# A change to a kernel

A Trainium2 kernel in raw Bass. Each change is traced through the code before it is run; then its result is given, and at the end why.

## The inputs

From the reference program:

~~~python
kernel_name = 'mk_gnn_preln_d2_gnn_r8_7c22e3'
_drawn_inputs = setup_inputs
def setup_inputs(seed: int=0):
    np.random.seed(seed)
    _w = jnp.asarray
    def _rec_inputs():
        import jax
        import jax.numpy as jnp
        _gk = jax.random.key(seed)
        x = -6.415e-05 + 1 * jax.random.normal(jax.random.fold_in(_gk, 1), (6250, 512), jnp.float32)
        _s = jax.random.randint(jax.random.fold_in(_gk, 2), (50000,), 0, 6250, jnp.int32)
        _d = jax.random.randint(jax.random.fold_in(_gk, 3), (50000,), 0, 6250, jnp.int32)
        _loop = jnp.arange(6250, dtype=jnp.int32)
        src = jnp.concatenate([_s, _d, _loop])
        dst = jnp.concatenate([_d, _s, _loop])
        _o = jnp.argsort(dst, stable=True)
        src = src[_o]
        dst = dst[_o]
        edge_weight = jax.random.uniform(jax.random.fold_in(_gk, 13), (106250,), jnp.float32, 0.0, 0.999994)
        return (x, src, dst, edge_weight)
    x, src, dst, edge_weight = _rec_inputs()
    def _L0_gnn_setup():
        import jax, jax.numpy as jnp
        import numpy as np
        N_NODES = 2500
        N_EDGES = 20000
        N_IN = 512
        N_OUT = 512
        key = jax.random.key(seed)
        k1, k2, k3, k4, k5 = jax.random.split(key, 5)
        x = jax.random.normal(k1, (N_NODES, N_IN), dtype=jnp.float32)
        vals = jax.random.uniform(k2, (N_EDGES,), dtype=jnp.float32)
        bound = 1.0 / np.sqrt(N_IN)
        weight = jax.random.uniform(k3, (N_OUT, N_IN), minval=-bound, maxval=bound, dtype=jnp.float32)
        row = jax.random.randint(k4, (N_EDGES,), 0, N_NODES, dtype=jnp.int32)
        col = jax.random.randint(k5, (N_EDGES,), 0, N_NODES, dtype=jnp.int32)
        return {'x': x, 'vals': vals, 'weight': weight, 'row': row, 'col': col}
    _L0_gnn_all = _L0_gnn_setup()
    _L0_gnn_in = {k: v for k, v in _L0_gnn_all.items() if k in ('weight',)}
    del _L0_gnn_all
    def _L1_gnn_setup():
        import jax, jax.numpy as jnp
        import numpy as np
        N_NODES = 6250
        D_IN = 512
        D_OUT = 512
        N_EDGES = 50000
        key = jax.random.key(seed)
        k1, k2, k3, k4 = jax.random.split(key, 4)
        features = jax.random.normal(k1, (N_NODES, D_IN), dtype=jnp.float32)
        limit = float(np.sqrt(6.0 / (D_IN + D_OUT)))
        weight = jax.random.uniform(k2, (D_IN, D_OUT), dtype=jnp.float32, minval=-limit, maxval=limit)
        edge_index = jax.random.randint(k3, (2, N_EDGES), 0, N_NODES, dtype=jnp.int64)
        edge_vals = jax.random.uniform(k4, (N_EDGES,), dtype=jnp.float32)
        return {'features': features, 'weight': weight, 'edge_vals': edge_vals, 'edge_index': edge_index}
    _L1_gnn_all = _L1_gnn_setup()
    _L1_gnn_in = {k: v for k, v in _L1_gnn_all.items() if k in ('weight',)}
    del _L1_gnn_all
    return {'x': x, 'src': src, 'dst': dst, 'edge_weight': edge_weight, 'L0_gnn_weight': _L0_gnn_in['weight'], 'L1_gnn_weight': _L1_gnn_in['weight']}
def setup_inputs(seed=0):
    import zlib
    import numpy as np
    out = dict(_drawn_inputs(seed))
    spreads = {}
    factors = {}
    for name, (base, spread) in spreads.items():
        noise = np.random.default_rng([zlib.crc32(name.encode()), seed]).standard_normal(out[name].shape)
        drawn = base * np.exp(spread * noise) if base else spread * noise
        out[name] = jnp.asarray(drawn.astype(out[name].dtype))
    for name, factor in factors.items():
        out[name] = (out[name] * factor).astype(out[name].dtype)
    return out
~~~

## The kernel

This version passes the check below. Parts that the changes do not touch are left out, as marked.

~~~python
from contextlib import ExitStack
import concourse.bass as bass
from concourse import mybir
from concourse.alu_op_type import AluOpType as ALU
F32 = mybir.dt.float32
F16 = mybir.dt.float16
I32 = mybir.dt.int32
ACT = mybir.ActivationFunctionType
AX = mybir.AxisListType
DVE = mybir.EngineType.DVE
P = 128
NODES = 6250
D = 512
KB = D // P
EDGES = 106250
EPS = 1e-5
TILES = -(-NODES // P)
LAST = NODES - (TILES - 1) * P
EP = 125
EC = EDGES // EP
BC = 50
BLOCKS = EC // BC
GC = 10
GROUPS = BC // GC
BT = 2
SLOT_GROUP = (0, 2)
EARLY = 16
COUNTING = 6
UNIT_LOG = 2
UNIT = 1 << UNIT_LOG
REC = 2
CHUNK_STARTS = 400
UCOLS = -(-(-(-(EP * BC) // UNIT) + TILES) // P)
COLS = UCOLS * UNIT
BLOCK_UNITS = UCOLS * P
CHUNK_UNITS_LOG = 7 - UNIT_LOG
CHUNK_UNITS = 1 << CHUNK_UNITS_LOG
MAX_UNITS = (EDGES + (UNIT - 1) * BLOCKS * TILES) // UNIT
U = 12
H = 3
PARTS = U // H
CHUNKS = -(-((MAX_UNITS + TILES * (CHUNK_UNITS - 1)) // CHUNK_UNITS) // U) * U
PASSES = CHUNKS // U
SPAN = 18
USE_AT = 11
PART_AT = (2, 6, 9, 13)
TAIL_PART_AT = (1, 2, 3, 4)
BODY = 2 * SPAN
BODIES = CHUNKS // BODY - 1
TAIL = 2 * H
SPREAD_CHUNKS = BODIES * BODY + TAIL
TCHUNKS = -(-CHUNKS // P) * P
SPILL = CHUNKS * CHUNK_UNITS
OH = BC * TILES
ZW = OH // 2
ZR = 5
UROW = UNIT * REC
TABLE_ROWS = 3 * ZW * P // UROW
TW = TILES + 1
MASKS = 6
assert EP * EC == EDGES and BLOCKS * BC == EC and GROUPS * GC == BC
assert EARLY + BT * BLOCKS == TILES + 1 and EARLY % 4 == 0 and 2 * COUNTING + 4 <= BLOCKS
assert EP * BC // UNIT + TILES <= 2048
assert BODY % U == 0 and SPAN == 6 * H and PARTS == 4 and 2 * BODIES + 1 == TILES and SPREAD_CHUNKS <= CHUNKS
assert OH % 2 == 0 and ZW % ZR == 0 and SPILL + BLOCKS * BLOCK_UNITS <= TABLE_ROWS
assert EP * BC + TILES * (UNIT - 1) <= BLOCK_UNITS * UNIT and TCHUNKS * CHUNK_UNITS <= TABLE_ROWS
def build_gnn(nc, x, src, dst, edge_weight, w0, w1, out):
    with ExitStack() as ctx:
        def sb(name, shape, dt):
            return ctx.enter_context(nc.sbuf_tensor(name, shape, dt))
        def bcast(ap, axis, n):
            shape = list(ap.shape)
            shape.insert(axis, n)
            return ap.unsqueeze(axis).to_broadcast(shape)
        def sem(name):
            return ctx.enter_context(nc.semaphore(name))
        table = nc.dram_tensor("sorted_units", [TABLE_ROWS, UROW], F32).ap()
        support = [nc.dram_tensor(f"support{n}", [NODES, D], F32).ap() for n in range(2)]
        x1_dram = nc.dram_tensor("x1", [NODES, D], F32).ap()
        col_count_dram = nc.dram_tensor("group_counts", [BLOCKS * GROUPS, GC * TILES], F16).ap()
        chunk_tile_dram = nc.dram_tensor("chunk_tile", [1, TCHUNKS], I32).ap()
        acc = sb("acc", [P, TILES * D], F32)
        onehot = acc[0:EP, 0:BLOCKS * OH // 2].bitcast(F16)
        row_ring = sb("row_ring", [P, U * D], F32)
        rows = [row_ring[:, j * D:(j + 1) * D] for j in range(U)]
        carved = [0]
        def carve(partitions, shape, dt):
            size = 1
            for n in shape:
                size *= n
            at, carved[0] = carved[0], carved[0] + size
            assert carved[0] <= U * D
            ap = row_ring[0:partitions, at:at + size]
            if dt != F32:
                ap = ap.bitcast(dt)
            if len(shape) == 2:
                ap = ap.rearrange("p (a b) -> p a b", a=shape[0])
            if len(shape) == 3:
                ap = ap.rearrange("p (a b c) -> p a b c", a=shape[0], b=shape[1])
            return ap
        work = sb("work", [P, 2 * GC * (P + COLS + REC * COLS)], F32)
        unit_mask = [work[:, u * BLOCKS * TILES:(u + 1) * BLOCKS * TILES].rearrange("p (b t) -> p b t", b=BLOCKS)
                     for u in range(MASKS)]
        group_count = work[0:BLOCKS * GROUPS, 0:GC * TILES // 2].bitcast(F16)
        start_term, after_term = [
            work[0:TILES, u * BLOCKS * TW // 2:(u + 1) * BLOCKS * TW // 2].bitcast(F16)
            .rearrange("p (b t) -> p b t", b=BLOCKS) for u in range(2)]
        before_term = work[0:TILES, BLOCKS * TW:2 * BLOCKS * TW].rearrange("p (b t) -> p b t", b=BLOCKS)
        sel = work[:, 0:U * P].rearrange("p (j m) -> p j m", j=U)
        perm_row = [work[0:EP, h * GC * P:(h + 1) * GC * P].rearrange("p (k m) -> p k m", k=GC)
                    for h in range(2)]
        perm_col = [work[0:EP, 2 * GC * P + h * GC * COLS:2 * GC * P + (h + 1) * GC * COLS]
                    .rearrange("p (k m) -> p k m", k=GC) for h in range(2)]
        perm_val = [work[0:EP, 2 * GC * (P + COLS) + h * GC * REC * COLS:2 * GC * (P + COLS) + (h + 1) * GC * REC * COLS]
                    .rearrange("p (k v m) -> p k v m", k=GC, v=REC) for h in range(2)]
        row_index = sb("row_index", [P, TCHUNKS], I32)
        local_row = sb("local_row", [P, TCHUNKS], F32)
        weight = sb("weight", [P, TCHUNKS], F32)
        chunk_tile = sb("chunk_tile_sb", [1, TCHUNKS], I32)
        staged_index = sb("staged_index", [P, U], I32)
        wt = [sb(f"wt{n}", [P, KB, D], F32) for n in range(2)]
        xin = [sb(f"xin{j}", [P, D], F32) for j in range(4)]
        hid = [sb(f"hid{j}", [P, D], F32) for j in range(2)]
        hidt = [sb(f"hidt{j}", [P, D], F32) for j in range(2)]
        sup = [sb(f"sup{j}", [P, D], F32) for j in range(2)]
        stats = sb("stats", [P, 4, 6], F32)
        mv = sb("mv", [P, 4, 2], F32)
        std = sb("std", [P, 4, 1], F32)
        rstd = sb("rstd", [P, 4, 1], F32)
        nmr = sb("nmr", [P, 4, 1], F32)
        edge_src = carve(EP, [EC], I32)
        edge_dst = carve(EP, [EC], I32)
        edge_w = carve(EP, [EC], F32)
        edge_loc = carve(EP, [EC], I32)
        edge_tile = edge_loc.bitcast(F32)
        edge_pack = edge_src.bitcast(F32)
        place = sb("place", [EP, BC], F32)
        place_i = sb("place_i", [EP, BC], I32)
        prow_i = sb("prow_i", [EP, BC], I32)
        pcol_i = sb("pcol_i", [EP, BC], I32)
        prow = [sb(f"prow{h}", [EP, BC], F32) for h in range(2)]
        pcol = [sb(f"pcol{h}", [EP, BC], F32) for h in range(2)]
        ranked = [carve(EP, [GC, TILES], F32) for h in range(2)]
        col_count = sb("col_count", [P, BLOCKS, TW], F16)
        units_i = sb("units_i", [TILES, BLOCKS], I32)
        units_f = sb("units_f", [TILES, BLOCKS], F32)
        units_to = sb("units_to", [TILES, BLOCKS], F32)
        units_before = sb("units_before", [TILES, BLOCKS], F32)
        chunks_i = sb("chunks_i", [TILES, 1], I32)
        chunks_f = sb("chunks_f", [TILES, 1], F32)
        unit_start = weight[:, 0:BLOCKS * TW].rearrange("p (b t) -> p b t", b=BLOCKS)
        unit_shift = local_row[:, 0:BLOCKS * TW].rearrange("p (b t) -> p b t", b=BLOCKS)
        shift_step = carve(P, [BLOCKS, TILES], F32)
        unit_dest = sb("unit_dest", [P, BLOCKS, UCOLS], F32)
        unit_dest_i = sb("unit_dest_i", [P, BLOCKS * UCOLS], I32)
        chunk_mask = carve(P, [TCHUNKS // P, TILES], F32)
        chunk_start = sb("chunk_start", [P, TILES], F32)
        chunk_tile_f = sb("chunk_tile_f", [P, TCHUNKS // P], F32)
        chunk_tile_i = sb("chunk_tile_i", [P, TCHUNKS // P], I32)
        unit_out = [sb(f"unit_out{h}", [P, UCOLS * UNIT, REC], F32) for h in range(2)]
        dest_now = [sb(f"dest_now{h}", [P, UCOLS], I32) for h in range(2)]
        chunk_rows = [rows[g if g < 4 else g + U - 8][:, 0:P * REC] for g in range(TCHUNKS // P)]
        pack_i = xin[0][:].bitcast(I32)
        loc_i = xin[1][:].bitcast(I32)
        wload = [[hid[0], hid[1], hidt[0], hidt[1]][q] for q in range(KB)]
        iota = sb("iota", [P, P], F32)
        unit_id = sb("unit_id", [P, UCOLS], F32)
        chunk_id = sb("chunk_id", [P, TCHUNKS // P], F32)
        spill = sb("spill", [P, BLOCKS], F32)
        before = sb("before", [EP, EP], F16)
        pick = sb("pick", [EP, 2 * P - 1], F16)
        col_before = sb("col_before", [P, BC], F16)
        ones16 = sb("ones16", [P, 1], F16)
        ones32 = sb("ones32", [TILES, 1], F32)
        tile_before = sb("tile_before", [TILES, TW], F32)
        tile_after_neg = sb("tile_after_neg", [TILES, TW], F32)
        tile_chunks = sb("tile_chunks", [TILES, TW], F32)
        tile_same = sb("tile_same", [TILES, TW], F32)
        ident = sb("ident", [P, P], F32)
        zeros = sb("zeros", [P, ZW // ZR], F32)
        zeros_wide = bcast(zeros[:], 1, ZR)
        eps = sb("eps", [P, 1], F32)
        chunk_limit = sb("chunk_limit", [1, TILES], F32)
        tile_late = sb("tile_late", [1, TILES], F32)
        late_f = sb("late_f", [1, 1], F32)
        late_i = sb("late_i", [1, 1], I32)
        bank = [ctx.enter_context(nc.psum_tensor(f"bank{i}", [P, D], F32)) for i in range(8)]
        block = ctx.enter_context(nc.Block())
        filled = sem("filled")
        constants = sem("constants")
        edges_loaded = sem("edges_loaded")
        weights_loaded = sem("weights_loaded")
        table_zeroed = sem("table_zeroed")
        prep = sem("prep")
        onehot_ready = sem("onehot_ready")
        counted = sem("counted")
        group_count_ready = sem("group_count_ready")
        col_count_out = sem("col_count_out")
        col_count_in = sem("col_count_in")
        col_start_ready = sem("col_start_ready")
        tile_counts = sem("tile_counts")
        unit_steps = sem("unit_steps")
        start_terms = sem("start_terms")
        starts_ready = sem("starts_ready")
        starts_copied = sem("starts_copied")
        dest_steps = sem("dest_steps")
        unit_masked = sem("unit_masked")
        unit_dest_done = sem("unit_dest_done")
        chunk_tile_out = sem("chunk_tile_out")
        chunk_tile_in = sem("chunk_tile_in")
        late_steps = sem("late_steps")
        w0t_ready = sem("w0t_ready")
        w0_copied = sem("w0_copied")
        rank_ready = sem("rank_ready")
        ranked_done = sem("ranked_done")
        placed = sem("placed")
        place_steps = sem("place_steps")
        perm_steps = sem("perm_steps")
        perm_ready = sem("perm_ready")
        perm_weighted = sem("perm_weighted")
        permuted = sem("permuted")
        units_out = sem("units_out")
        scattered = [sem(f"scattered{h}") for h in range(2)]
        onehot_zeroed = sem("onehot_zeroed")
        rows_loaded = [sem(f"rows_loaded{half}") for half in range(2)]
        rows_turned = sem("rows_turned")
        table_steps = sem("table_steps")
        table_ready = [sem(f"table_ready{half}") for half in range(2)]
        class Dense:
            def __init__(self, n):
                self.n = n
                self.x_loaded = [sem(f"x_loaded{n}{j}") for j in range(4)]
                self.x1_ready = sem(f"x1_ready{n}")
                self.x1_stored = [sem(f"x1_stored{n}{j}") for j in range(4)]
                self.stats_done = sem(f"stats_done{n}")
                self.mv_ready = sem(f"mv_ready{n}")
                self.std_ready = sem(f"std_ready{n}")
                self.rstd_ready = sem(f"rstd_ready{n}")
                self.norm_ready = sem(f"norm_ready{n}")
                self.hid_ready = sem(f"hid_ready{n}")
                self.turned = sem(f"turned{n}")
                self.hidt_ready = sem(f"hidt_ready{n}")
                self.product = sem(f"product{n}")
                self.sup_ready = sem(f"sup_ready{n}")
                self.sup_stored = [sem(f"sup_stored{n}{j}") for j in range(2)]
        class Layer:
            def __init__(self, n):
                self.n = n
                self.index_staged = sem(f"index_staged{n}")
                self.gathered = [sem(f"gathered{n}_{j}") for j in range(U)]
                self.sel_ready = sem(f"sel_ready{n}")
                self.summed = sem(f"summed{n}")
                self.added = sem(f"added{n}")
        dense = [Dense(0), Dense(1)]
        layer = [Layer(0), Layer(1)]
        acc_zeroed = sem("acc_zeroed")
        fin_loaded = [sem(f"fin_loaded{j}") for j in range(4)]
        fin_ready = sem("fin_ready")
        fin_stored = [sem(f"fin_stored{j}") for j in range(4)]
        FILLS = 14
        CONSTANTS = 17
        def wait_alone(eng, signal, value):
            if isinstance(value, int):
                eng.wait_ge(signal, value)
            else:
                value = eng.to_reg(value)
                eng.wait_ge(filled, FILLS)
                eng.wait_ge(signal, value)
        def tiles_of(body):
            def run(eng):
                for t in range(4):
                    body(t, t, P)
                with eng.Fori(1, TILES // 4) as it:
                    for j in range(4):
                        body(it * 4 + j, j, P)
                body(TILES - 1, 0, LAST)
            return run
        def two_forms(eng, spread, general):
            eng.wait_ge(late_steps, 3)
            late = eng.value_load(late_i[0:1, 0:1], min_val=0, max_val=TILES)
            with eng.If(late < 1):
                spread()
            with eng.Else():
                general()
        def spans(eng, body):
            body(0)
            body(1)
            with eng.Fori(2, BODIES) as it:
                body(it)
        def rows_of(t):
            return LAST if isinstance(t, int) and t == TILES - 1 else P
        def tile_rows(dram, t, n):
            if isinstance(t, int):
                return dram[t * P:t * P + n, :]
            return dram[bass.ds(t * P, n), :]
        def tile_acc(t, n):
            if isinstance(t, int):
                return acc[0:n, t * D:(t + 1) * D]
            return acc[0:n, bass.ds(t * D, D)]
        @block.sync
        def _(sp):
# ... lines 302 to 306 left out
            def load_tiles(d, source):
                def load(t, j, n):
                    if not isinstance(t, int) or t >= 4:
                        wait_alone(sp, d.hid_ready, t - 3)
                        if d.n == 1:
                            wait_alone(sp, d.x1_stored[j], (t - j) * 4)
                    sp.dma_start(xin[j][0:n, :], tile_rows(source, t, n)).then_inc(d.x_loaded[j], 16)
                return load
            def store_x1(t, j, n):
                d = dense[1]
                wait_alone(sp, d.x1_ready, t + 1)
                sp.dma_start(tile_rows(x1_dram, t, n), xin[j][0:n, :]).then_inc(d.x1_stored[j], 16)
# ... lines 319 to 323 left out
            for q in range(3):
                sp.dma_start(flat[q].rearrange("p (z w) -> p z w", z=ZR), zeros_wide).then_inc(table_zeroed, 16)
            for t in range(4, COUNTING + 5):
                load(t, t % 4, P)
            sp.wait_ge(group_count_ready, 1)
# ... lines 329 to 331 left out
            sp.dma_start(col_count[0:BC, :, 0:TILES],
                         col_count_dram.rearrange("(b g) (c t) -> (g c) b t", g=GROUPS, t=TILES))\
                .then_inc(col_count_in, 16)
            for t in range(COUNTING + 5, EARLY + 2):
                load(t, t % 4, P)
            sp.wait_ge(dest_steps, 6)
# ... lines 338 to 340 left out
            sp.dma_start(chunk_tile[:], chunk_tile_dram).then_inc(chunk_tile_in, 16)
            with sp.Fori(EARLY // 4, TILES // 4 - 1) as it:
                for j in range(4):
                    load(it * 4 + (j + 2), (j + 2) % 4, P)
            load(TILES - 3, 2, P)
            load(TILES - 2, 3, P)
            load(TILES - 1, 0, LAST)
            sp.wait_ge(scattered[0], 16 * UCOLS * -(-BLOCKS // 2))
            sp.wait_ge(scattered[1], 16 * UCOLS * (BLOCKS // 2))
            by_chunk = table[0:TCHUNKS * CHUNK_UNITS, :].rearrange("(c u) r -> c (u r)", u=CHUNK_UNITS)
            for g in range(TCHUNKS // P):
# ... lines 352 to 356 left out
                def tiles_in_turn(load, store):
                    load(0, 0, 0)
                    load(1, 1, 0)
                    with sp.Fori(0, BODIES - 1) as it:
                        for j in range(2):
                            store(it * 2 + j, j)
                            load(it * 2 + (j + 2), j, it + 1)
                    store(TILES - 3, 0)
                    load(TILES - 1, 0, BODIES)
                    store(TILES - 2, 1)
                    store(TILES - 1, 0)
                def load_x(t, j, uses):
                    if not isinstance(uses, int) or uses:
                        wait_alone(sp, d.hid_ready, t - 1)
                        wait_alone(sp, d.x1_stored[j], uses * 16)
                    sp.dma_start(xin[j][0:rows_of(t), :], tile_rows(x, t, rows_of(t))).then_inc(d.x_loaded[j], 16)
                def store_x1(t, j):
                    wait_alone(sp, d.x1_ready, t + 1)
                    sp.dma_start(tile_rows(x1_dram, t, rows_of(t)), xin[j][0:rows_of(t), :])\
                        .then_inc(d.x1_stored[j], 16)
# ... lines 377 to 380 left out
                def load_x1(t, j, uses):
                    if not isinstance(uses, int) or uses:
                        wait_alone(sp, fin_stored[j], uses * 16)
                    sp.dma_start(xin[j][0:rows_of(t), :], tile_rows(x1_dram, t, rows_of(t)))\
                        .then_inc(fin_loaded[j], 16)
                def store_out(t, j):
                    wait_alone(sp, fin_ready, t + 1)
                    sp.dma_start(tile_rows(out, t, rows_of(t)), xin[j][0:rows_of(t), :]).then_inc(fin_stored[j], 16)
# ... lines 389 to 395 left out
                def step(t, j):
                    load(t + 2, (j + 2) % 4, P)
                    store_x1(t, j, P)
# ... lines 399 to 412 left out
                def load_x1(t, j, n):
                    if not isinstance(t, int) or t >= 4:
                        wait_alone(sp, fin_stored[j], (t - j) * 4)
                    sp.dma_start(xin[j][0:n, :], tile_rows(x1_dram, t, n)).then_inc(fin_loaded[j], 16)
# ... lines 417 to 419 left out
        def _(pool):
            g = nc.gpsimd
            for buf, value in ((before, 1.0), (pick, 0.0), (col_before, 1.0), (ones16, 1.0), (ones32, 1.0),
# ... lines 423 to 425 left out
                g.memset(buf[:], value).then_inc(filled, 1)
            g.iota(unit_id[:], pattern=[[P, UCOLS]], base=0, channel_multiplier=1,
                   allow_small_or_imprecise_dtypes=True).then_inc(filled, 1)
            g.iota(iota[:], pattern=[[1, P]], base=0, channel_multiplier=0,
# ... lines 430 to 452 left out
            def scatter(b, h):
                wait_alone(pool, units_out, b * 2 + 2)
                for u in range(UCOLS):
                    g.indirect_dma_start(
                        table, bass.IndirectOffsetOnAxis(ap=dest_now[h][:, u:u + 1], axis=0),
                        unit_out[h][:, u * UNIT:(u + 1) * UNIT, :].rearrange("p r v -> p (r v)"), None)\
                        .then_inc(scattered[h], 16)
            def zero_onehot(b):
                wait_alone(pool, ranked_done, b * GROUPS + GROUPS)
                g.tensor_copy(acc[:, bass.ds(b * ZW, ZW)].rearrange("p (z w) -> p z w", z=ZR), zeros_wide)\
                    .then_inc(onehot_zeroed, 1)
# ... lines 464 to 472 left out
                def gather(j):
                    g.indirect_dma_start(rows[j][:], None, support[ly.n],
                                         bass.IndirectOffsetOnAxis(ap=staged_index[:, j:j + 1], axis=0))\
                        .then_inc(ly.gathered[j], 16)
# ... lines 477 to 484 left out
                def part(it, h):
                    wait_alone(pool, ly.index_staged, it * PARTS + (h + 1))
                    for j in range(h * H, h * H + H):
                        gather(j)
# ... lines 489 to 493 left out
            def zero_acc(t, j, n):
                wait_alone(pool, dense[1].x1_ready, t + 1)
                g.tensor_copy(tile_acc(t, P).rearrange("p (z w) -> p z w", z=KB), bcast(zeros[:, 0:P], 1, KB))\
                    .then_inc(acc_zeroed, 1)
            def spread():
                gather_loop(layer[0], SPREAD_CHUNKS)
                gather_loop(layer[1], SPREAD_CHUNKS)
            def general():
                gather_loop(layer[0], CHUNKS)
                tiles_of(zero_acc)(pool)
                gather_loop(layer[1], CHUNKS)
            two_forms(pool, spread, general)
        @block.tensor
        def _(pe):
            mm = nc.tensor.matmul
            pe.wait_ge(constants, CONSTANTS)
            def turn_tile(d, t, j, n):
                pe.wait_ge(d.hid_ready, t + 1)
                if not isinstance(t, int) or t >= 2:
                    pe.wait_ge(d.hidt_ready, t - 1)
                for q in range(KB):
                    last = nc.tensor.transpose(bank[j % 2][:, q * P:q * P + n], hid[j % 2][0:n, q * P:(q + 1) * P],
                                               ident[0:n, 0:n])
                last.then_inc(d.turned, 1)
            def product_part(d, t, j, n, q):
                if q == 0:
                    pe.wait_ge(d.hidt_ready, t + 1)
                    if not isinstance(t, int) or t >= 2:
                        pe.wait_ge(d.sup_ready, t - 1)
                part = mm(bank[2 + j % 2][0:n, :], hidt[j % 2][:, q * P:q * P + n], wt[d.n][:, q, :],
                          start=(q == 0), stop=(q == KB - 1))
                if q == KB - 1:
                    part.then_inc(d.product, 1)
            def product(d, t, j, n):
                for q in range(KB):
                    product_part(d, t, j, n, q)
            def slot(t, j2):
                if not isinstance(t, int) or t < TILES:
                    turn_tile(dense[0], t, j2, rows_of(t))
                if not isinstance(t, int) or t >= 1:
                    product(dense[0], t - 1, 1 - j2, rows_of(t - 1))
# ... lines 535 to 541 left out
            def count_block(b, first=False, last=False):
                pe.wait_ge(onehot_ready, b + 1)
                for gr in range(GROUPS):
                    end = last and gr == GROUPS - 1
                    count = mm(bank[4][:, 0:GC * TILES], pick[:, bass.ds(P - 1 - gr - b * GROUPS, P)],
                               onehot[:, bass.ds(b * OH + gr * GC * TILES, GC * TILES)],
                               start=(first and gr == 0), stop=end)
                    if end:
                        count.then_inc(counted, 1)
            count_block(0, first=True)
            for b in range(1, BLOCKS):
                count_block(b, last=(b == BLOCKS - 1))
                t = b // 2 - 2
                if b % 2 == 0 and 0 <= t < COUNTING:
                    slot(t, t % 2)
            for t in range(COUNTING, COUNTING + 2):
                slot(t, t % 2)
            pe.wait_ge(col_count_in, 16)
# ... lines 560 to 578 left out
            mm(bank[7][:, CHUNK_STARTS:CHUNK_STARTS + TILES], chunks_f[:].to_broadcast([TILES, P]), tile_before[:, 1:TW],
               start=True, stop=True).then_inc(starts_ready, 1)
            for t in range(COUNTING + 2, EARLY):
                slot(t, t % 2)
            pe.wait_ge(starts_copied, 6)
# ... lines 584 to 587 left out
                def step(t, j):
                    turn_tile(d, t + 1, (j + 1) % 4, P)
                    product(d, t, j, P)
# ... lines 591 to 614 left out
            def permute(b, h, gr):
                if gr == 0 and (not isinstance(b, int) or b >= 2):
                    pe.wait_ge(units_out, b * 2 - 2)
                no = (GROUPS * h + gr) % 2
                pe.wait_ge(perm_ready, b * GROUPS + (gr + 1))
                pe.wait_ge(perm_weighted, b * GROUPS + (gr + 1))
                for i in range(GC):
                    last = mm(bank[6 + h][:, 0:REC * COLS], perm_row[no][:, i, :],
                              perm_val[no][:, i, :, :].rearrange("p v c -> p (v c)"),
                              start=(gr == 0 and i == 0), stop=(gr == GROUPS - 1 and i == GC - 1))
                last.then_inc(permuted, 1)
            def sort_step(b, h, first=False, last=False):
                for gr in range(GROUPS):
                    if gr < GROUPS - 2 and not last:
                        rank(b, h, gr + 2)
                    if gr >= GROUPS - 2 and not last and not (isinstance(b, int) and b == BLOCKS - 1):
                        rank(b + 1, 1 - h, gr + 2 - GROUPS)
                    for i in range(BT):
                        if SLOT_GROUP[i] == gr and not last:
                            slot(b * BT + (EARLY + i), i)
                    if not first:
                        permute(b - 1, 1 - h, gr)
# ... lines 637 to 654 left out
            def chunk(ly, c, j, uses):
                pe.wait_ge(ly.sel_ready, c + 1)
                pe.wait_ge(ly.gathered[j], uses * 16 + 16)
                if not isinstance(c, int) or c >= 4:
                    pe.wait_ge(ly.added, c - 3)
                mm(bank[4 + j % 4][:], sel[:, j, :], rows[j][:], start=True, stop=True).then_inc(ly.summed, 1)
            def spread():
                def layer_spread(ly, d):
                    def body(it):
                        for k in range(2):
                            t = it * 2 + (k - 2)
                            dense_too = d is not None and (not isinstance(it, int) or t >= 0)
                            if dense_too:
                                turn_tile(d, t, k, P)
                            for i in range(SPAN):
                                at = k * SPAN + i
                                chunk(ly, it * BODY + at, at % U, it * (BODY // U) + at // U)
                                if dense_too and i in PART_AT:
                                    product_part(d, t, k, P, PART_AT.index(i))
                    spans(pe, body)
                    if d is not None:
# ... lines 676 to 689 left out
            def general():
                def layer_loop(ly):
                    for j in range(U):
                        chunk(ly, j, j, 0)
                    with pe.Fori(1, PASSES) as it:
                        for j in range(U):
                            chunk(ly, it * U + j, j, it)
                layer_loop(layer[0])
                dense_phase(dense[1])
                layer_loop(layer[1])
            two_forms(pe, spread, general)
        @block.vector
        def _(dve):
# ... lines 703 to 715 left out
            def statistics(d, t, j, n, use):
                dve.wait_ge(d.x_loaded[j], use * 16 + 16)
                if d.n == 1:
                    v.tensor_tensor(xin[j][0:n, :], xin[j][0:n, :], tile_acc(t, n), ALU.add)\
                        .then_inc(d.x1_ready, 1)
                    dve.wait_ge(d.x1_ready, t + 1)
                v.bn_stats(stats[0:n, j, :], xin[j][0:n, :]).then_inc(d.stats_done, 1)
                wait_alone(dve, d.stats_done, t + 1)
                v.bn_aggr(mv[0:n, j, :], stats[0:n, j, :]).then_inc(d.mv_ready, 1)
            def scales(d, t, j, n):
                dve.wait_ge(d.std_ready, t + 1)
                v.reciprocal(rstd[0:n, j, :], std[0:n, j, :]).then_inc(d.rstd_ready, 1)
                dve.wait_ge(d.rstd_ready, t + 1)
                v.tensor_scalar(nmr[0:n, j, :], mv[0:n, j, 0:1], rstd[0:n, j, :], -1.0, ALU.mult, ALU.mult)\
                    .then_inc(d.norm_ready, 1)
            def copy_turned(d, t, j, n):
                dve.wait_ge(d.turned, t + 1)
                if not isinstance(t, int) or t >= 2:
                    dve.wait_ge(d.product, t - 1)
                v.tensor_copy(hidt[j % 2][:].rearrange("p (q m) -> p q m", q=KB)[:, :, 0:n],
                              bank[j % 2][:].rearrange("p (q m) -> p q m", q=KB)[:, :, 0:n])\
                    .then_inc(d.hidt_ready, 1)
            def slot(t, i, uses):
                some = not isinstance(t, int)
                if some or t + 1 < TILES:
                    scales(dense[0], t + 1, (i + 1) % 4, rows_of(t + 1))
                if some or t + 2 < TILES:
                    statistics(dense[0], t + 2, (i + 2) % 4, rows_of(t + 2), uses + (i + 2) // 4)
            def onehots(b):
                v.tensor_tensor(onehot[:, b * OH:(b + 1) * OH].rearrange("p (k t) -> p k t", k=BC),
                                bcast(edge_tile[:, b * BC:(b + 1) * BC], 2, TILES),
                                bcast(iota[0:EP, 0:TILES], 1, BC), ALU.is_equal).then_inc(onehot_ready, 1)
# ... lines 748 to 750 left out
            for b in range(1, BLOCKS):
                onehots(b)
                t = b // 2 - 2
                if b == 3:
                    scales(dense[0], 0, 0, P)
                if b % 2 == 0 and 0 <= t < COUNTING:
                    slot(t, t % 4, t // 4)
            for t in range(COUNTING, COUNTING + 2):
                slot(t, t % 4, t // 4)
            dve.wait_ge(tile_counts, BLOCKS)
            steps = iter(range(1, 100))
            def counted_step(ins):
                n = next(steps)
                ins.then_inc(unit_steps, 1)
                dve.wait_ge(unit_steps, n)
# ... lines 766 to 768 left out
            def term(out, per_block, per_tile):
                v.tensor_tensor(out, bcast(per_block[:], 2, TW), bcast(per_tile[:], 1, BLOCKS), ALU.mult)\
                    .then_inc(start_terms, 1)
# ... lines 772 to 782 left out
            counted_step(v.tensor_copy(chunks_f[:], chunks_i[:]))
            slot(COUNTING + 2, (COUNTING + 2) % 4, (COUNTING + 2) // 4)
            dve.wait_ge(starts_copied, 6)
            def dest_step(n, ins):
                ins.then_inc(dest_steps, 1)
                dve.wait_ge(dest_steps, n)
            uid = bcast(unit_id[:], 1, BLOCKS)
            dest_step(1, v.tensor_tensor(shift_step[:], unit_shift[:, :, 1:TW], unit_shift[:, :, 0:TILES],
                                         ALU.subtract))
            for first in range(0, UCOLS, MASKS):
                some = range(first, min(first + MASKS, UCOLS))
                if first:
                    dve.wait_ge(unit_dest_done, first)
# ... lines 796 to 799 left out
                for u in some:
                    dve.wait_ge(unit_masked, u + 1)
                    v.tensor_reduce(unit_dest[:, :, u], unit_mask[u - first], AX.X, ALU.add)\
                        .then_inc(unit_dest_done, 1)
                    t = COUNTING + 3 + u // 2
                    if u % 2 == 0 and t < EARLY:
                        slot(t, t % 4, t // 4)
            dve.wait_ge(unit_dest_done, UCOLS)
            dest_step(2, v.tensor_tensor(unit_dest[:], unit_dest[:], uid, ALU.add))
            v.tensor_tensor(unit_dest_i[:].rearrange("p (b u) -> p b u", b=BLOCKS), unit_dest[:],
                            bcast(unit_shift[:, :, 0], 2, UCOLS), ALU.add).then_inc(dest_steps, 1)
            dest_step(4, v.tensor_tensor(chunk_mask[:], bcast(chunk_id[:], 2, TILES),
                                         bcast(chunk_start[:], 1, TCHUNKS // P), ALU.is_ge))
# ... lines 813 to 820 left out
                def norm(t, j, n, use):
                    statistics(d, t, j, n, use)
                    scales(d, t, j, n)
                def step(t, j, it):
                    norm(t + 1, (j + 1) % 4, P, it + (j + 1) // 4)
                    copy_turned(d, t, j, P)
# ... lines 827 to 837 left out
            def rank(b, h, gr):
                no = (GROUPS * h + gr) % 2
                group = b * GROUPS + gr
                dve.wait_ge(rank_ready, group + 1)
                v.tensor_tensor(ranked[no][:], bank[4 + no][0:EP, 0:GC * TILES].rearrange("p (k t) -> p k t", k=GC),
                                onehot[:, bass.ds(group * GC * TILES, GC * TILES)]
                                .rearrange("p (k t) -> p k t", k=GC), ALU.mult).then_inc(ranked_done, 1)
                dve.wait_ge(ranked_done, group + 1)
                v.tensor_reduce(place[:, gr * GC:(gr + 1) * GC], ranked[no][:], AX.X, ALU.add).then_inc(placed, 1)
# ... lines 847 to 875 left out
            def sort_step(b, h, pair, first=False, last=False):
                for gr in range(GROUPS):
                    for i in range(BT):
                        if SLOT_GROUP[i] == gr and not last:
                            slot(b * BT + (EARLY + i), 2 * h + i, pair + EARLY // 4)
                    if not last:
                        rank(b, h, gr)
                    if not first:
                        operands(b - 1, 1 - h, gr)
                if not last:
                    places(b, h)
# ... lines 887 to 908 left out
            def select(ly, c, j):
                if not isinstance(c, int) or c >= U:
                    dve.wait_ge(ly.summed, c - (U - 1))
                v.tensor_scalar(sel[:, j, :], iota[:], local_row[:, bass.ds(c, 1)], weight[:, bass.ds(c, 1)],
                                ALU.is_equal, ALU.mult).then_inc(ly.sel_ready, 1)
            def add(ly, c, j, where):
                dve.wait_ge(ly.summed, c + 1)
                if not isinstance(c, int) or c >= 1:
                    dve.wait_ge(ly.added, c)
                at = acc[:, bass.ds(where, D)]
                v.tensor_tensor(at, bank[4 + j % 4][:], at, ALU.add).then_inc(ly.added, 1)
            def places_of(first):
                _, where = nc.values_load_multi_w_load_instructions(
                    chunk_tile[0:1, bass.ds(first, U)], engines=[DVE], min_val=0, max_val=(TILES - 1) * D,
                    skip_runtime_bounds_check_because="a count of at most TILES - 1 comparisons, times D")
                return where
            def finish(t, j, n, uses):
                dve.wait_ge(fin_loaded[j], uses * 16 + 16)
                v.scalar_tensor_tensor(out=xin[j][0:n, :], in0=tile_acc(t, n), scalar=0.0, in1=xin[j][0:n, :],
                                       op0=ALU.max, op1=ALU.add).then_inc(fin_ready, 1)
# ... lines 929 to 966 left out
                    def one(it):
                        where = places_of(it * U)
                        for j in range(U):
                            add(ly, it * U + j, j, where[j])
                            select(ly, it * U + (U + j), j)
# ... lines 972 to 992 left out
        def _(act):
            a = nc.scalar
            act.wait_ge(constants, CONSTANTS)
            def root(d, t, j, n):
                act.wait_ge(d.mv_ready, t + 1)
                a.activation(std[0:n, j, :], mv[0:n, j, 1:2], ACT.Sqrt, bias=eps[0:n, :]).then_inc(d.std_ready, 1)
            def hidden(d, t, j, j2, n):
                act.wait_ge(d.norm_ready, t + 1)
                if not isinstance(t, int) or t >= 2:
                    act.wait_ge(d.turned, t - 1)
                a.activation(hid[j2][0:n, :], xin[j][0:n, :], ACT.Relu, bias=nmr[0:n, j, :],
                             scale=rstd[0:n, j, :]).then_inc(d.hid_ready, 1)
            def copy_turned(d, t, j2, n):
                act.wait_ge(d.turned, t + 1)
                if not isinstance(t, int) or t >= 2:
                    act.wait_ge(d.product, t - 1)
                a.copy(hidt[j2][:].rearrange("p (q m) -> p q m", q=KB)[:, :, 0:n],
                       bank[j2][:].rearrange("p (q m) -> p q m", q=KB)[:, :, 0:n]).then_inc(d.hidt_ready, 1)
            def store(d, t, j2, n):
                act.wait_ge(d.product, t + 1)
                if not isinstance(t, int):
                    act.wait_ge(d.sup_stored[j2], (t - j2) * 8)
                elif t >= 2:
                    act.wait_ge(d.sup_stored[j2], (t - j2) * 8)
                a.copy(sup[j2][0:n, :], bank[2 + j2][0:n, :]).then_inc(d.sup_ready, 1)
                act.wait_ge(d.sup_ready, t + 1)
                act.dma_start(tile_rows(support[d.n], t, n), sup[j2][0:n, :]).then_inc(d.sup_stored[j2], 16)
            def slot(t, i):
                d, some = dense[0], not isinstance(t, int)
                if some or t + 1 < TILES:
                    hidden(d, t + 1, (i + 1) % 4, (i + 1) % 2, rows_of(t + 1))
                if some or t + 2 < TILES:
                    root(d, t + 2, (i + 2) % 4, rows_of(t + 2))
            def slot_turned(t, i):
                if not isinstance(t, int) or t < TILES:
                    copy_turned(dense[0], t, i % 2, rows_of(t))
            def slot_store(t, i):
                if not isinstance(t, int) or t >= 1:
                    store(dense[0], t - 1, (i + 1) % 2, rows_of(t - 1))
            def early(t):
                slot(t, t % 4)
                slot_turned(t, t % 4)
                slot_store(t, t % 4)
# ... lines 1036 to 1040 left out
            root(dense[0], 1, 1, P)
            for t in range(COUNTING):
                early(t)
            act.wait_ge(counted, 1)
            a.copy(group_count, bank[4][0:BLOCKS * GROUPS, 0:GC * TILES]).then_inc(group_count_ready, 1)
            for t in range(COUNTING, COUNTING + 2):
                early(t)
            halves = ((0, 10), (10, BLOCKS))
# ... lines 1049 to 1063 left out
            a.copy(chunk_start[:], bank[7][:, CHUNK_STARTS:CHUNK_STARTS + TILES]).then_inc(starts_copied, 1)
            for t in range(COUNTING + 2, EARLY):
                early(t)
            def dense_phase(d):
                def norm(t, j, n):
                    root(d, t, j, n)
                    hidden(d, t, j, j % 2, n)
                norm(0, 0, P)
                norm(1, 1, P)
                def step(t, j):
                    norm(t + 2, (j + 2) % 4, P)
                    store(d, t, j % 2, P)
# ... lines 1076 to 1086 left out
            def units(b, h):
                act.wait_ge(permuted, b * GROUPS + GROUPS)
                if not isinstance(b, int):
                    act.wait_ge(scattered[h], (b - h) * (8 * UCOLS))
                elif b >= 2:
                    act.wait_ge(scattered[h], 16 * UCOLS * (b // 2))
                a.copy(unit_out[h][:], bank[6 + h][:, 0:REC * COLS]
                       .rearrange("p (v c) -> p c v", v=REC)).then_inc(units_out, 1)
                a.copy(dest_now[h][:], unit_dest_i[:, bass.ds(b * UCOLS, UCOLS)]).then_inc(units_out, 1)
            def weigh(b, h, gr):
                no = (GROUPS * h + gr) % 2
                group = b * GROUPS + gr
                act.wait_ge(perm_steps, group + 1)
                if not isinstance(b, int) or group >= 2:
                    act.wait_ge(permuted, group - 1)
                for i in range(GC):
                    last = a.activation(perm_val[no][:, i, 1, :], perm_col[no][:, i, :], ACT.Copy,
                                        scale=edge_w[:, bass.ds(group * GC + i, 1)])
                last.then_inc(perm_weighted, 1)
            def sort_step(b, h, first=False, last=False):
                for gr in range(GROUPS):
                    here = gr in SLOT_GROUP and not last
                    if here:
                        i = SLOT_GROUP.index(gr)
                        t, ring = b * BT + (EARLY + i), 2 * h + i
                        slot(t, ring)
                    if not first:
# ... lines 1114 to 1131 left out
            def stage(ly, first, h):
                if not isinstance(first, int) or first >= U:
                    act.wait_ge(ly.summed, first + (H - U))
                a.copy(staged_index[:, h * H:(h + 1) * H], row_index[:, bass.ds(first, H)]).then_inc(ly.index_staged, 1)
# ... lines 1136 to 1144 left out
                def zero_acc(t):
                    act.wait_ge(d.x1_ready, t + 1)
                    a.copy(tile_acc(t, P).rearrange("p (z w) -> p z w", z=KB), bcast(zeros[:, 0:P], 1, KB))\
                        .then_inc(acc_zeroed, 1)
# ... lines 1149 to 1169 left out
                        def normed(t):
                            root(d, t, t % 2, rows_of(t))
                            zero_acc(t)
                            hidden(d, t, t % 2, t % 2, rows_of(t))
# ... lines 1174 to 1184 left out
                def stage_indices(ly):
                    if ly is not layer[0]:
                        for h in range(PARTS):
                            stage(ly, h * H, h)
                    with act.Fori(1, PASSES) as it:
                        for h in range(PARTS):
                            stage(ly, it * U + h * H, h)
# ... lines 1192 to 1194 left out
                def store_out(t, j, n):
                    act.wait_ge(fin_ready, t + 1)
                    act.dma_start(tile_rows(out, t, n), xin[j][0:n, :]).then_inc(fin_stored[j], 16)
# ... lines 1198 to 1201 left out
def kernel(x, src, dst, edge_weight, L0_gnn_weight, L1_gnn_weight):
    import numpy as np
    import concourse.bacc as bacc
    from concourse.bass_utils import run_bass_kernel_spmd as run
    nc = bacc.Bacc("TRN2", target_bir_lowering=False, num_devices=1)
    arrays = {"x": x, "src": src, "dst": dst, "edge_weight": edge_weight, "w0": L0_gnn_weight, "w1": L1_gnn_weight}
    arrays = {f"in_{k}": np.ascontiguousarray(a) for k, a in arrays.items()}
    args = [nc.dram_tensor(k, a.shape, mybir.dt.from_np(a.dtype), kind="ExternalInput").ap()
            for k, a in arrays.items()]
    out = nc.dram_tensor("out_0", (NODES, D), F32, kind="ExternalOutput").ap()
    build_gnn(nc, *args, out)
    return run(nc, [arrays], core_ids=[0]).results[0]["out_0"]
~~~

## The check

Each version is built for the chip and then run in the instruction-level simulator with its race detector on. The run must end, and the outputs must be finite and agree with the reference within bounds. A version can fail by a data race, a semaphore race, a deadlock, NaN or inf, wrong values, a read of memory that it has not written, or a refusal by the build. The simulator fills memory that was never written with NaN and refuses most reads of bytes that still belong to an earlier tile.

## Change 1, to the kernel above

~~~diff
--- before.py
+++ after.py
@@ -25,7 +25,7 @@
 BT = 2
 SLOT_GROUP = (0, 2)
 EARLY = 16
-COUNTING = 6
+COUNTING = 5
 UNIT_LOG = 2
 UNIT = 1 << UNIT_LOG
 REC = 2
~~~

### Trace

1. Hunk 1: `COUNTING` goes from 6 to 5. It touches the assert `2 * COUNTING + 4 <= BLOCKS`; the sync engine's load ranges; the `slot` ranges on TensorE, VectorE and ScalarE; `xin[0..3]`, `hid`, `hidt`, `sup`, banks 0 to 3; and the dense semaphores of layer 0. No shapes change.

2. Constants. EC = 850, BLOCKS = 17, GROUPS = 5, TILES = 49, EARLY = 16. UCOLS = ceil((ceil(6250/4) + 49)/128) = ceil(1612/128) = 13. The assert reads 14 <= 17 and holds.

3. TensorE coverage. In the count loop, `t = b // 2 - 2` with b even and `0 <= t < COUNTING`: b = 4 gives slot 0, b = 8 slot 2, b = 12 slot 4; b = 14 gives t = 5, now skipped. Then `range(5, 7)` gives 5 and 6, and `range(7, 16)` gives 7 to 15. Each slot 0 to 15 is issued once, with parity `t % 2`.

4. ScalarE coverage. `range(5)` gives 0 to 4, then the `group_count` copy, then 5 and 6, then `range(7, 16)`. All sixteen `early` calls remain, in order.

5. VectorE coverage. Slots 0 to 4 in the onehot loop, 5 and 6 after it, then `slot(COUNTING + 2, ...)` = `slot(7, 3, 1)`. Does the `unit_dest` loop still reach slot 15? There `t = COUNTING + 3 + u // 2` for even u below 13: u = 0 gives 8, u = 2 gives 9, u = 6 gives 11, u = 12 gives 14. With COUNTING = 6 these were 9 to 15. Now the last is 14, and `slot(15, ...)` is not issued by this loop. The lines left out in this part did not change, and the printed ranges already tiled 0 to 15 exactly in the passing version.

6. What slot 15 carried. `slot(t)` does `scales(t + 1)` and `statistics(t + 2)`. After slot 14, `scales` has run for tiles 0 to 15, so `rstd_ready` = `norm_ready` = 16. `statistics` has run for tiles 0 to 16, so `stats_done` = `mv_ready` = 17. Missing are `scales(16)` and `statistics(17)`.

7. VectorE's next slot. `sort_step` calls `slot(b * BT + (EARLY + i), 2 * h + i, ...)`; b = 0, i = 0 is slot 16, whose first act is `scales(d, 17, 1, P)`. It starts with `dve.wait_ge(d.std_ready, t + 1)`, that is `std_ready` >= 18.

8. Can `std_ready` reach 18? Only `root` increments it, once per tile. ScalarE's `early(15)` runs `hidden(16)` first, with `act.wait_ge(d.norm_ready, t + 1)` = 17. `norm_ready` stands at 16, and its next increment is inside `scales(17)`, behind the wait of step 7. `root(17)` follows `hidden(16)` on the same sequencer and also needs `mv_ready` >= 18, which only a later `statistics` gives. `std_ready` therefore stops at 17, after `root(16)` in `early(14)`. VectorE waits on ScalarE and ScalarE on VectorE, on every schedule.

9. Is a fault met before this cycle? Sync engine: the first range `range(4, 10)` loads tiles 4 to 9. Load 9 waits `hid_ready` >= 6, which is `hidden(5)` in `early(4)`; that comes before `act.wait_ge(counted, 1)` and needs `scales(5)` from VectorE slot 4, still inside the onehot loop. `counted` needs TensorE slots 0 to 4, which need `hidden(4)` and `copy_turned(3)`, both in the first five `early` calls. So `group_count_ready` and `col_count_in` arrive.

10. VectorE slots 5 and 6 need tiles 7 and 8, loaded in the first range; slot 7 needs tile 9, also there. TensorE slot 6 needs `hidden(6)` from `early(5)` and `copy_turned(5)`, both issued before the `starts_copied` copies, so `starts_ready` is reached. The second range `range(10, 18)` loads tiles 10 to 17; load 17 waits `hid_ready` >= 14, met in `early(12)`.

11. Buffer reuse up to the hang. Every wait in `turn_tile`, `product_part`, `hidden`, `copy_turned`, `store` and `load` is indexed by the tile number, and tiles 0 to 15 are handled in unbroken order, so each count still names the same producer. `xin[j]` is overwritten only after `wait_alone(sp, d.hid_ready, t - 3)`. Ring index `t % 4` and use count `t // 4` follow t as before. Bank 4 is read only after `counted`.

12. The lines that call `sort_step`, and `operands`, `places` and TensorE's `rank`, are left out; the cycle rests on the printed `slot`, `scales`, `hidden` and `root`.

13. Weighing: the build constraints hold and no unordered access arises before tile 16. The dropped VectorE slot 15 leaves `norm_ready` at 16 while ScalarE needs 17, and `std_ready` at 17 while VectorE needs 18. The forecast is a certain deadlock at the start of the sort phase.

Verdict before the run: it deadlocks (chance of passing: 3 in 100).

### Result

The version deadlocked.

~~~text
DeadlockException: Deadlock detected!
simulate(): machine quiescent with 39 timeline(s) still parked — deadlock:
  core 0 I-10354: parked on SemWait { wait: SyncWait { sync_type: semaphore, id: 156, ant_name: Some("norm_ready0"), wait_mode: sem_ge_imm, wait_value: Some(17), wait_reg: None }, receive_overhead_ns: 4 }
  core 0 I-12556: parked on SemWait { wait: SyncWait { sync_type: semaphore, id: 157, ant_name: Some("hid_ready0"), wait_mode: sem_ge_reg, wait_value: None, wait_reg: Some("SP_tmp_136") }, receive_overhead_ns: 0 }
  core 0 I-12585: parked on SemWait { wait: SyncWait { sync_type: semaphore, id: 126, ant_name: Some("ranked_done"), wait_mode: sem_ge_reg, wait_value: None, wait_reg: Some("Pool_tmp_581") }, receive_overhead_ns: 8 }
  core 0 I-1637: parked on SemWait { wait: SyncWait { sync_type: semaphore, id: 126, ant_name: Some("ranked_done"), wait_mode: sem_ge_imm, wait_value: Some(1), wait_reg: None }, receive_overhead_ns: 29 }
[cut]
~~~

## Trying a fix

Step 5 found this fault and step 8 its cycle: the parked norm_ready0 wait for 17 is ScalarE's hidden(16) in early(15). The visible part of the cut list lacks std_ready0. The repair must supply VectorE slot 15 after slot 14 and before sort_step, keeping COUNTING at 5.

~~~diff
--- before.py
+++ after.py
@@ -805,4 +805,6 @@
                     if u % 2 == 0 and t < EARLY:
                         slot(t, t % 4, t // 4)
+            for t in range(COUNTING + 3 + -(-UCOLS // 2), EARLY):
+                slot(t, t % 4, t // 4)
             dve.wait_ge(unit_dest_done, UCOLS)
             dest_step(2, v.tensor_tensor(unit_dest[:], unit_dest[:], uid, ALU.add))
~~~

The added range is 15 to 16, so slot(15, 3, 3) runs scales(16) and statistics(17). Its inputs exist: root(16) is in early(14), and load 17 precedes the sync engine's dest_steps wait. norm_ready and mv_ready then reach 17 and 18, which release hidden(16) and root(17). The call keeps its old place after the last reduce and adds no storage. A fault hidden in the omitted code remains the small risk. Chance of passing: 94 in 100.

The patched version passed the check.

The run confirms that issuing VectorE's slot 15 before the sort phase ends the deadlock and that no later fault was hidden in the simulator; the patched version was not run on a chip. The patch cures the fault: it keeps `COUNTING = 5` and gives up nothing. The new range starts where the reduce loop stops, so it also covers a smaller `COUNTING`. The printed loops of TensorE and ScalarE already issue slots 0 to 15 and need no such addition.

## Why change 1 failed

The rule comes from the code: VectorE must issue `slot` for every t below `EARLY`, because waits such as `act.wait_ge(d.norm_ready, t + 1)` count one increment per tile. Before the change, the seven slots of the reduce loop ended exactly at 15, and that protected the kernel.

A chip would hang too (not run); the Trainium skill, "Debugging Trainium Hangs", names unsatisfiable semaphore waits as a cause of hangs.

The trace in hindsight. Steps 5 to 8 decided the case, and they hold. Step 5 assumed that the left-out lines issue no further slot. Steps 6, 8, 9 and 10 counted first-tile calls that are left out: `statistics` of tiles 0 and 1, `root` and `hidden` of tile 0. Step 7 took b = 0, h = 0 for the left-out first call of `sort_step`. The deadlock bears out step 5's assumption, and the patched version, which adds that one slot and passes, bears it out again. The pass also agrees with steps 9 to 11, which expected no other fault before tile 16.

To carry over. When a constant shifts where a sequence of per-tile steps is split across several loops, list the indices that each engine issues, above all in a loop whose trip count is fixed by another constant, and check that they meet the next phase without a gap. One skipped step leaves every later wait that counts that step's semaphores one increment short.
